# Key transposes moved to the DMA queue, a reworked normalisation schedule, and a reordered attention-to-FFN hand-over with a split final tile

A Trainium2 kernel in raw Bass for eight cores, reviewed for correctness before it was run.

## The reference

~~~python
import numpy as np
import jax
import jax.numpy as jnp
def _softmax(x, axis=-1):
    return jax.nn.softmax(x, axis=axis)
def _gelu(x):
    return jax.nn.gelu(x, approximate=True)
def _silu(x):
    return jax.nn.silu(x)
def _sigmoid(x):
    return jax.nn.sigmoid(x)
def _layernorm(x, axis=-1, eps=1e-5):
    m = jnp.mean(x, axis=axis, keepdims=True)
    v = jnp.var(x, axis=axis, keepdims=True)
    return (x - m) / jnp.sqrt(v + eps)
def _scatter_add(tgt, idx, src, axis=0):
    return tgt.at[idx].add(src)
def _segment_sum(src, seg, n):
    return jax.ops.segment_sum(src, seg, n)
kernel_name = 'mk_sandwich_d1_jaxref_1024_bdba94'
def setup_inputs(seed: int = 0):
    np.random.seed(seed)
    _w = jnp.asarray
    def _L0_attn_setup():
        import jax, jax.numpy as jnp
        import numpy as np
        B, S, H = (8, 2048, 1024)
        key = jax.random.key(seed)
        k1, k2, k3 = jax.random.split(key, 3)
        x = jax.random.normal(k1, (B, S, H), dtype=jnp.float32)
        W_qkv = jax.random.normal(k2, (3 * H, H), dtype=jnp.float32) / np.sqrt(H)
        W_out = jax.random.normal(k3, (H, H), dtype=jnp.float32) / np.sqrt(H)
        return {'x': x, 'W_qkv': W_qkv, 'W_out': W_out}
    _L0_attn_in = _L0_attn_setup()
    def _L0_ffn_setup():
        import jax, jax.numpy as jnp
        import numpy as np
        NUM_EXPERTS = 8
        TOP_K = 2
        key = jax.random.key(seed)
        ks = jax.random.split(key, 4)
        B, S, H, F = (4, 4096, 1024, 4096)
        x = jax.random.normal(ks[0], (B, S, H), dtype=jnp.float32)
        router_w = jax.random.normal(ks[1], (H, NUM_EXPERTS), dtype=jnp.float32) * 0.02
        w1 = jax.random.normal(ks[2], (H, F), dtype=jnp.float32) * 0.02
        b1 = jnp.zeros((F,), dtype=jnp.float32)
        w2 = jax.random.normal(ks[3], (F, H), dtype=jnp.float32) * 0.02
        b2 = jnp.zeros((H,), dtype=jnp.float32)
        return {'x': x, 'router_w': router_w, 'w1': w1, 'b1': b1, 'w2': w2, 'b2': b2}
    _L0_ffn_in = _L0_ffn_setup()
    _d = {
        "L0_attn_x": _L0_attn_in["x"],
        "L0_attn_W_qkv": _L0_attn_in["W_qkv"],
        "L0_attn_W_out": _L0_attn_in["W_out"],
        "L0_ffn_router_w": _L0_ffn_in["router_w"],
        "L0_ffn_w1": _L0_ffn_in["w1"],
        "L0_ffn_b1": _L0_ffn_in["b1"],
        "L0_ffn_w2": _L0_ffn_in["w2"],
        "L0_ffn_b2": _L0_ffn_in["b2"],
    }
    _x0 = _d["L0_attn_x"]
    _d["L0_attn_x"] = jax.random.normal(jax.random.fold_in(jax.random.key(seed), 1), (4, 4096, 1024), dtype=_x0.dtype)
    del _x0
    return _d
def reference(L0_attn_x, L0_attn_W_qkv, L0_attn_W_out, L0_ffn_router_w, L0_ffn_w1, L0_ffn_b1, L0_ffn_w2, L0_ffn_b2):
    def _L0_attn_ref(x, W_qkv, W_out):
        import jax, jax.numpy as jnp
        import numpy as np
        B, S, H = (8, 2048, 1024)
        h = x.shape[-1]
        scale = 1.0 / np.sqrt(h).astype(np.float32)
        y = jnp.einsum('bsh,oh->bso', x, W_qkv).reshape(*x.shape, 3)
        q, k, v = (y[..., 0], y[..., 1], y[..., 2])
        scores = jnp.einsum('bqh,bkh->bqk', q, k) * scale
        attn = jax.nn.softmax(scores, axis=-1)
        ctx = jnp.einsum('bqk,bkh->bqh', attn, v)
        out = jnp.einsum('bsh,oh->bso', ctx, W_out)
        return out
    def _L0_ffn_ref(x, router_w, w1, b1, w2, b2):
        import jax, jax.numpy as jnp
        import numpy as np
        NUM_EXPERTS = 8
        TOP_K = 2
        B, S, H = x.shape
        xt = x.reshape(-1, H)
        router_logits = jnp.matmul(xt, router_w)
        router_probs = jax.nn.softmax(router_logits, axis=-1)
        top_k_probs, top_k_indices = jax.lax.top_k(router_probs, TOP_K)
        top_k_probs = top_k_probs / jnp.sum(top_k_probs, axis=-1, keepdims=True)
        one_hot = jax.nn.one_hot(top_k_indices, NUM_EXPERTS, dtype=xt.dtype)
        combine = jnp.einsum('tk,tke->te', top_k_probs, one_hot)
        expert_out = jnp.matmul(jax.nn.gelu(jnp.matmul(xt, w1) + b1), w2) + b2
        out = expert_out * jnp.sum(combine, axis=-1, keepdims=True)
        return out.reshape(B, S, H)
    x = L0_attn_x
    x = x + _layernorm(_L0_attn_ref(_layernorm(x, axis=-1), L0_attn_W_qkv, L0_attn_W_out), axis=-1)
    x = x + _layernorm(_L0_ffn_ref(_layernorm(x, axis=-1), L0_ffn_router_w, L0_ffn_w1, L0_ffn_b1, L0_ffn_w2, L0_ffn_b2), axis=-1)
    return x
~~~

## The kernel before

This version passed the check below.

~~~python
import numpy as np
import ml_dtypes
import concourse.bass as bass
import concourse.mybir as mybir
from concourse.bass_utils import run_bass_kernel_spmd
F32 = mybir.dt.float32
BF16 = mybir.dt.bfloat16
AF = mybir.ActivationFunctionType
ALU = mybir.AluOpType
AX = mybir.AxisListType.X
H = 1024
HC = 8
TQ = 2048
NQT = 16
NQG = 4
TKV = 4096
NKT = 32
FF = 4096
NFC = 32
ENGINES = ("sync", "gpsimd", "vector", "scalar", "tensor")
SEM_OF = {"vector": "vS", "scalar": "sS", "tensor": "tS", "gpsimd": "gS"}
RING = {"sync": ("ySy", 16), "gpsimd": ("yGp", 24)}
SEM_NAMES = (["vS", "sS", "tS", "gS"]
             + [f"ySy{i}" for i in range(16)]
             + [f"yGp{i}" for i in range(24)])
class Queues:
    def __init__(self):
        self.items = {e: [] for e in ENGINES}
        self.count = {n: 0 for n in SEM_NAMES}
        self.issued = {"sync": 0, "gpsimd": 0}
    def put(self, eng, fn, after=(), sig=True):
        name = SEM_OF[eng] if sig else None
        if sig:
            self.count[name] += 1
        self.items[eng].append((tuple(t for t in after if t), fn, name, 1))
        return (name, self.count[name]) if sig else None
    def dma(self, eng, fn, after=()):
        base, size = RING[eng]
        k = self.issued[eng]
        self.issued[eng] += 1
        name = f"{base}{k % size}"
        turn = [(name, self.count[name])] if self.count[name] else []
        self.count[name] += 16
        self.items[eng].append((tuple(t for t in after if t) + tuple(turn),
                                fn, name, 16))
        return (name, self.count[name])
    def now(self, eng):
        n = SEM_OF[eng]
        return (n, self.count[n]) if self.count[n] else None
    def emit(self, block, sems):
        for eng in ENGINES:
            def body(e, items=self.items[eng]):
                seen = {}
                for after, fn, name, inc in items:
                    for s, v in after:
                        if v > seen.get(s, 0):
                            e.wait_ge(sems[s], v)
                            seen[s] = v
                    ins = fn(e)
                    if name is not None:
                        ins.then_inc(sems[name], inc)
            getattr(block, eng)(body)
def build_program():
    nc = bass.Bass("TRN2", target_bir_lowering=False)
    def dram(name, shape, dt, kind="ExternalInput"):
        return nc.dram_tensor(name, shape, dt, kind=kind).ap()
    xo = dram("xo", [TQ, H], F32)
    xr = dram("xr", [TQ, H], F32)
    wq = dram("wq", [H, H], F32)
    wk = dram("wk", [H, H], F32)
    wv = dram("wv", [H, H], F32)
    wo = dram("wo", [H, H], F32)
    w1 = dram("w1", [H, FF], F32)
    w2 = dram("w2", [FF, H], F32)
    b1r = dram("b1r", [128, 32], F32)
    b2t = dram("b2t", [128, H], F32)
    rwr = dram("rwr", [128, 64], F32)
    idb = dram("idb", [128, 128], BF16)
    y = dram("y", [TQ, H], F32, "ExternalOutput")
    qs = dram("qs", [NQT, 128, H], BF16, "Internal")
    x2s = dram("x2s", [NQT, 128, H], F32, "Internal")
    xns = dram("xns", [TQ, H], BF16, "Internal")
    Q = Queues()
    V = lambda fn, after=(), sig=True: Q.put("vector", fn, after, sig)
    A = lambda fn, after=(), sig=True: Q.put("scalar", fn, after, sig)
    G = lambda fn, after=(), sig=True: Q.put("gpsimd", fn, after, sig)
    DS = lambda o, i, after=(): Q.dma(
        "sync", lambda e, o=o, i=i: e.dma_start(o, i), after)
    DG = lambda o, i, after=(): Q.dma(
        "gpsimd", lambda e, o=o, i=i: e.dma_start(o, i), after)
    DT = lambda o, i, after=(): Q.dma(
        "sync", lambda e, o=o, i=i: e.dma_start_transpose(o, i), after)
    def MM(o, l, m, first, last, after=(), sig=False):
        return Q.put("tensor", lambda e, o=o, l=l, m=m, f=first, s=last:
                     e.matmul(o, l, m, start=f, stop=s), after, sig)
    def TP(o, i, after=(), sig=False):
        return Q.put("tensor", lambda e, o=o, i=i:
                     e.transpose(o, i, ident[:, :]), after, sig)
    KB = 1024
    arena = nc.alloc_sbuf_tensor("arena", [128, 212800], mybir.dt.uint8)
    base = nc.sbuf_base - 212800
    def at(name, cols, dt, off):
        return nc.alloc_sbuf_tensor_at(name, [128, cols], dt,
                                       offset=base + off)
    R1, R2 = 0, 64 * KB
    T1, T2, AM, BM = 128 * KB, 144 * KB, 160 * KB, 176 * KB
    ST, QT, SM = 192 * KB, 200 * KB, 204 * KB
    xnT = at("xnT", HC * TKV, BF16, R1)
    w1b = at("w1b", HC * FF, BF16, R1)
    xn = at("xn", NKT * H, BF16, R2)
    w2b = at("w2b", NFC * H, BF16, R2)
    wqb = at("wqb", HC * H, BF16, T1)
    wkb = at("wkb", HC * H, BF16, T2)
    wvb = at("wvb", HC * H, BF16, T1)
    wob = at("wob", HC * H, BF16, T2)
    am = at("am", HC * H, BF16, AM)
    bm = at("bm", HC * H, BF16, BM)
    qst = [at(f"qst{n}", 4 * H, BF16, o)
           for n, o in enumerate((ST, BM, BM + 8 * KB))]
    pb = [at(f"pb{p}", TKV, BF16, T1 + p * 8 * KB) for p in range(2)]
    pT = [at(f"pT{p}", NKT * 128, BF16, T2 + p * 8 * KB) for p in range(2)]
    xf = [at(f"xf{p}", H, F32, AM + p * 4 * KB) for p in range(3)]
    xnb = [at(f"xnb{p}", H, BF16, AM + 12 * KB + p * 2 * KB) for p in range(2)]
    ub = [at(f"ub{p}", H, BF16, ST + p * 2 * KB) for p in range(2)]
    uT = [at(f"uT{p}", H, BF16, ST + 4 * KB + p * 2 * KB) for p in range(2)]
    qt = [at(f"qt{p}", H, BF16, QT + p * 2 * KB) for p in range(2)]
    x2T = [at(f"x2T{p}", HC * 512, BF16, T1 + p * 8 * KB) for p in range(2)]
    h1 = [at("h1a", 16 * 512, BF16, T2), at("h1b", 16 * 512, BF16, BM)]
    x2r = [at(f"x2r{p}", H, F32, AM + p * 4 * KB) for p in range(2)]
    yt = [at(f"yt{p}", H, F32, AM + 8 * KB + p * 4 * KB) for p in range(2)]
    b2b = at("b2b", H, F32, ST)
    small = [SM]
    def sm(name, cols, dt=F32):
        t = at(name, cols, dt, small[0])
        small[0] += (cols * (4 if dt is F32 else 2) + 31) // 32 * 32
        assert small[0] <= 212800
        return t
    ident = sm("ident", 128, BF16)
    eps = sm("eps", 1)
    mhalf = sm("mhalf", 1)
    b1f = sm("b1f", 32)
    rwb = sm("rwb", 64, BF16)
    st = sm("st", 4 * 12)
    mva = sm("mva", 2 * NKT)
    rsa = sm("rsa", NKT)
    nma = sm("nma", NKT)
    nmx = sm("nmx", 8)
    lsm = sm("lsm", 8)
    esm = sm("esm", 8)
    cfs = sm("cfs", 8)
    lws = sm("lws", 8)
    nmi = sm("nmi", 2)
    lsu = sm("lsu", 2)
    lin = sm("lin", 2)
    st1 = sm("st1", 2 * 12)
    st2 = sm("st2", 2 * 12)
    mv1 = sm("mv1", 2 * 2)
    mv2 = sm("mv2", 2 * 2)
    rs1 = sm("rs1", 2)
    rs2 = sm("rs2", 2)
    nm1 = sm("nm1", 2)
    nm2 = sm("nm2", 2)
    rl = sm("rl", 32)
    rmx = sm("rmx", 4)
    rex = sm("rex", 32)
    rsu = sm("rsu", 4)
    rt8 = sm("rt8", 32)
    rw4 = sm("rw4", 8)
    sc = sm("sc", 2 * 4)
    s2 = sm("s2", 2 * 4)
    ve = sm("ve", 2)
    sr = sm("sr", 2)
    pAll = nc.alloc_psum_tensor("pAll", [128, 4096], F32)
    bank = [pAll[:, b * 512:(b + 1) * 512] for b in range(8)]
    pair = [pAll[:, b * 1024:(b + 1) * 1024] for b in range(4)]
    tbank = [pAll[:, b * 512:(b + 1) * 512].bitcast(BF16) for b in range(8)]
    t_eps = V(lambda e: e.memset(eps[:, :], 1e-5))
    t_mh = V(lambda e: e.memset(mhalf[:, :], -0.5))
    t_id = DS(ident[:, :], idb[:, :])
    t_b1 = DS(b1f[:, :], b1r[:, :])
    t_q, t_k, t_x = [], [[], []], []
    def fetch_x(t):
        src = xo if t < NQT else xr
        row = (t % NQT) * 128
        t_x.append(DG(xn[:, t * H:(t + 1) * H], src[row:row + 128, :]))
    for c in range(HC):
        row = slice(c * 128, (c + 1) * 128)
        t_q.append(DG(wqb[:, c * H:(c + 1) * H], wq[row, :]))
        t_k[0].append(DG(wkb[:, c * H:c * H + 512], wk[row, 0:512]))
    for c in range(HC):
        row = slice(c * 128, (c + 1) * 128)
        t_k[1].append(DG(wkb[:, c * H + 512:(c + 1) * H], wk[row, 512:H]))
        if c in (2, 5, 7):
            fetch_x(len(t_x))
    for t in range(3, NQT):
        fetch_x(t)
    t_ln = [None] * NKT
    t_rs = {}
    units = [[t] for t in range(8)] + [[t, t + 1] for t in range(8, NKT, 2)]
    def columns(u, buf):
        t = units[u]
        return buf[:, t[0]:t[-1] + 1]
    def moments(u):
        t = units[u]
        return mva[:, 2 * t[0]:2 * t[-1] + 2].rearrange("p (t k) -> p t k",
                                                        k=2)
    def stats_x(u):
        agg = []
        for t in units[u]:
            s = (t % 4) * 12
            xt = xn[:, t * H:(t + 1) * H]
            a = V(lambda e, s=s, xt=xt: e.bn_stats(st[:, s:s + 6],
                                                   xt[:, 0:512]), [t_x[t]])
            b = V(lambda e, s=s, xt=xt: e.bn_stats(st[:, s + 6:s + 12],
                                                   xt[:, 512:1024]))
            agg.append(V(lambda e, s=s, t=t: e.bn_aggr(
                mva[:, 2 * t:2 * t + 2], st[:, s:s + 12]), [a, b]))
        mv, r = moments(u), columns(u, rsa)
        a = A(lambda e: e.activation(r, mv[:, :, 1], AF.Ln, bias=eps[:, 0:1]),
              agg + [t_eps])
        t_rs[u] = A(lambda e: e.activation(r, r, AF.Exp, scale=-0.5), [a])
    def apply_x(u):
        mv, r, m = moments(u), columns(u, rsa), columns(u, nma)
        a = V(lambda e: e.scalar_tensor_tensor(m, mv[:, :, 0], -1.0, r,
                                               ALU.mult, ALU.mult), [t_rs[u]])
        for t in units[u]:
            xt = xn[:, t * H:(t + 1) * H]
            t_ln[t] = V(lambda e, xt=xt, t=t: e.tensor_scalar(
                xt, xt, rsa[:, t:t + 1], nma[:, t:t + 1], ALU.mult, ALU.add),
                [a])
    units_done = [0]
    def norm_next():
        u = units_done[0]
        if u < len(units):
            stats_x(u)
        if 0 < u <= len(units):
            apply_x(u - 1)
        units_done[0] += 1
    t_xT = [None] * NKT
    free = {}
    def transpose_x(t):
        b = 6 + t % 2
        for j in range(HC):
            tok = TP(tbank[b][:, j * 128:(j + 1) * 128],
                     xn[:, t * H + j * 128:t * H + (j + 1) * 128],
                     [t_ln[t], t_id, free[b]] if j == 0 else (), j == HC - 1)
        dst = xnT[:, :].rearrange("p (c t) -> p c t", t=TKV)[
            :, :, t * 128:(t + 1) * 128]
        src = tbank[b].rearrange("p (c t) -> p c t", c=HC)
        t_xT[t] = free[b] = A(lambda e: e.copy(dst, src), [tok])
    t_am = [[None] * HC, [None] * HC]
    def am_part(i, half, c, b, aft):
        return MM(bank[b], wqb[:, c * H + i * 128:c * H + (i + 1) * 128],
                  wkb[:, c * H + half * 512:c * H + (half + 1) * 512],
                  c == 0, c == HC - 1, aft, c == HC - 1)
    def am_out(i, half, b, done):
        o = am[:, i * H + half * 512:i * H + (half + 1) * 512]
        if half == 1 or i % 2 == 0:
            t = A(lambda e: e.mul(o, bank[b], 0.03125), [done])
        else:
            t = V(lambda e: e.tensor_scalar(o, bank[b], 0.03125, None,
                                            ALU.mult), [done])
        t_am[half][i] = free[b] = t
    for c in range(HC):
        for i in range(HC):
            tok = am_part(i, 0, c, i, [t_q[c], t_k[0][c]] if i == 0 else ())
            if c == HC - 1:
                am_out(i, 0, i, tok)
    norm_next()
    norm_next()
    for c in range(HC):
        for i in range(4):
            aft = [t_k[1][c]] if i == 0 else []
            if c == 0:
                aft.append(free[i])
            tok = am_part(i, 1, c, i, aft)
            if c == HC - 1:
                am_out(i, 1, i, tok)
    for i in range(4, HC):
        b = i if i < 6 else i - 6
        for c in range(HC):
            tok = am_part(i, 1, c, b, [free[b]] if c == 0 else ())
        t = i - 4
        if t == 0:
            transpose_x(0)
            norm_next()
            am_out(i, 1, b, tok)
        elif t == 1:
            am_out(i, 1, b, tok)
            transpose_x(1)
            norm_next()
        else:
            am_out(i, 1, b, tok)
            if t == 2:
                norm_next()
            transpose_x(t)
    t_amm = tok
    t_v, t_o = [], []
    for c in range(0, HC, 2):
        t_v.append(DG(
            wvb[:, c * H:(c + 2) * H].rearrange("p (c o) -> p c o", c=2),
            wv[c * 128:(c + 2) * 128, :].rearrange("(c p) o -> p c o", p=128),
            [t_amm]))
        t_o.append(DG(
            wob[:, c * H:(c + 2) * H].rearrange("p (c o) -> p c o", c=2),
            wo[c * 128:(c + 2) * 128, :].rearrange("(c p) o -> p c o", p=128),
            [t_amm]))
    for t in range(NQT, NKT):
        fetch_x(t)
    t_rw = DG(rwb[:, :], rwr[:, :])
    t_qs = [None] * NQT
    rot = [2]
    def next_free():
        b = rot[0] % 6
        rot[0] += 1
        return b
    def project_q(g, j, toks):
        b = next_free()
        for i in range(HC):
            aft = []
            if i == 0:
                aft = [free[b]] + t_xT[4 * g:4 * g + 4]
            if g == 0 and j % 4 == 0:
                aft.append(t_am[j // 4][i])
            tok = MM(bank[b], am[:, i * H + j * 128:i * H + (j + 1) * 128],
                     xnT[:, i * TKV + g * 512:i * TKV + (g + 1) * 512],
                     i == 0, i == HC - 1, aft, i == HC - 1)
        o = qst[g % 3][:, :].rearrange("p (k j t) -> p k j t", k=4,
                                       j=HC)[:, :, j]
        s = bank[b].rearrange("p (k t) -> p k t", k=4)
        war = t_qs[4 * (g - 3)] if g >= 3 else None
        free[b] = A(lambda e: e.copy(o, s), [tok, war])
        toks.append(free[b])
    t_bm = []
    def form_b(n):
        hc, half = n // 2, n % 2
        b = next_free()
        for c in range(HC):
            aft = [free[b]] if c == 0 else []
            if n == 0:
                aft += [t_v[c // 2], t_o[c // 2]]
            tok = MM(bank[b], wvb[:, c * H + hc * 128:c * H + (hc + 1) * 128],
                     wob[:, c * H + half * 512:c * H + (half + 1) * 512],
                     c == 0, c == HC - 1, aft, c == HC - 1)
        o = bm[:, hc * H + half * 512:hc * H + (half + 1) * 512]
        free[b] = V(lambda e: e.tensor_copy(o, bank[b]),
                    [tok, t_qs[4], t_qs[8]])
        t_bm.append(free[b])
    norm_at = {0: (0, 0, 1, 2, 4, 6), 1: (0, 2), 3: (0, 2, 4, 6)}
    for g in range(NQG):
        toks = []
        for j in range(HC):
            for k in norm_at.get(g, ()):
                if k == j:
                    norm_next()
            project_q(g, j, toks)
            if j % 2 == 1:
                transpose_x(4 * (g + 1) + j // 2)
        d = DS(qs[4 * g:4 * g + 4].rearrange("k p f -> p k f"),
               qst[g % 3][:, :].rearrange("p (k f) -> p k f", k=4), toks)
        for k in range(4):
            t_qs[4 * g + k] = d
    for n in range(16):
        if n < 5:
            norm_next()
        form_b(n)
        if n < 12:
            transpose_x(20 + n)
    t_bmm = Q.now("tensor")
    t_qt, t_xf = {}, {}
    t_s, t_exp, t_cf, t_resc, t_pT = {}, {}, {}, {}, {}
    t_ctx, t_ub, t_uT, t_out = {}, {}, {}, {}
    t_x2, t_x2s, t_xnb, t_xns = {}, {}, {}, {}
    t_rstd = {}
    pair_free = {}
    out_free = [free[6], free[7]]
    def load_q(i):
        t_qt[i] = DS(qt[i % 2][:, :], qs[i],
                     [t_qs[i], t_s.get((i - 2, 3))])
    def load_x(i):
        t_xf[i] = DG(xf[i % 3][:, :], xo[i * 128:(i + 1) * 128, :],
                     [t_x2s.get(i - 3), t_xnb.get(i - 3), t_qs[NQT - 1]])
    def scores(i, c):
        p = i % 2
        pr = c % 2
        aft = [t_qt[i]]
        if i == 0:
            aft += t_xT[8 * c:8 * c + 8]
        if i == 0 and c < 2:
            aft += [free[2 * pr], free[2 * pr + 1]]
        else:
            aft.append(pair_free[pr])
        for j in range(HC):
            for hf in range(2):
                k = c * 1024 + hf * 512
                tok = MM(bank[2 * pr + hf], qt[p][:, j * 128:(j + 1) * 128],
                         xnT[:, j * TKV + k:j * TKV + k + 512],
                         j == 0, j == HC - 1,
                         aft if j == 0 and hf == 0 else (),
                         j == HC - 1 and hf == 1)
        t_s[(i, c)] = tok
        n = nmx[:, p * 4 + c:p * 4 + c + 1]
        mx = V(lambda e: e.tensor_reduce(n, pair[pr], AX, ALU.max,
                                         negate=True),
               [tok, t_cf.get(i - 2)])
        o = pb[p][:, c * 1024:(c + 1) * 1024]
        l = lsm[:, p * 4 + c:p * 4 + c + 1]
        pair_free[pr] = t_exp[(i, c)] = A(
            lambda e: e.activation(o, pair[pr], AF.Exp, bias=n, accum_out=l),
            [mx, t_bmm, t_cf.get(i - 2), t_pT.get(i - 2)])
    def softmax_tail(i):
        p = i % 2
        sl = slice(p * 4, p * 4 + 4)
        nm_, l_, e_, c_, w_ = (x[:, sl] for x in (nmx, lsm, esm, cfs, lws))
        mi, su, li = (x[:, p:p + 1] for x in (nmi, lsu, lin))
        a = V(lambda e: e.tensor_reduce(mi, nm_, AX, ALU.min),
              [t_exp[(i, 3)]])
        a = A(lambda e: e.activation(e_, nm_, AF.Exp, bias=mi, scale=-1.0),
              [a])
        a = V(lambda e: e.tensor_tensor(w_, e_, l_, ALU.mult), [a])
        a = V(lambda e: e.reduce_sum(su, w_, axis=AX), [a])
        a = V(lambda e: e.reciprocal(li, su), [a])
        t_cf[i] = V(lambda e: e.tensor_scalar(c_, e_, li, None, ALU.mult),
                    [a])
    def rescale(i):
        p = i % 2
        t_resc[i] = []
        for c in range(4):
            o = pb[p][:, c * 1024:(c + 1) * 1024]
            t_resc[i].append(V(lambda e, o=o, c=c: e.tensor_scalar(
                o, o, cfs[:, p * 4 + c:p * 4 + c + 1], None, ALU.mult),
                [t_cf[i]]))
    def transpose_p(i):
        p = i % 2
        t_pT[i] = DT(pT[p][:, :].rearrange("p (b q) -> p b q", q=128),
                     pb[p][:, :], t_resc[i] + [t_ctx.get(i - 2), t_bmm])
    def context(i):
        p = i % 2
        for kb in range(NKT):
            for hf in range(2):
                aft = []
                if hf == 0 and kb == 0:
                    aft = [t_pT[i], t_ub.get(i - 1)]
                    if i == 0:
                        aft += [free[4], free[5]]
                tok = MM(bank[4 + hf], pT[p][:, kb * 128:(kb + 1) * 128],
                         xn[:, kb * H + hf * 512:kb * H + (hf + 1) * 512],
                         kb == 0, kb == NKT - 1, aft,
                         kb == NKT - 1 and hf == 1)
        t_ctx[i] = tok
    def copy_u(i):
        o = ub[i % 2][:, :]
        t_ub[i] = A(lambda e: e.copy(o, pair[2]),
                    [t_ctx[i], t_uT.get(i - 2), t_qs[NQT - 1]])
    def transpose_u(i):
        p = i % 2
        t_uT[i] = DT(uT[p][:, :].rearrange("p (b q) -> p b q", q=128),
                     ub[p][:, :], [t_ub[i], t_out.get(i - 2)])
    def out_proj(i):
        p = i % 2
        for j in range(HC):
            for hf in range(2):
                aft = []
                if j == 0 and hf == 0:
                    aft = [t_uT[i]] + out_free
                    if i == 0:
                        aft += t_bm
                tok = MM(bank[6 + hf], uT[p][:, j * 128:(j + 1) * 128],
                         bm[:, j * H + hf * 512:j * H + (hf + 1) * 512],
                         j == 0, j == HC - 1, aft, j == HC - 1 and hf == 1)
        t_out[i] = tok
    def norm_small(i, src, stt, mv, rs, nm, after):
        p = i % 2
        s = p * 12
        a = V(lambda e: e.bn_stats(stt[:, s:s + 6], src[:, 0:512]), after)
        b = V(lambda e: e.bn_stats(stt[:, s + 6:s + 12], src[:, 512:1024]))
        a = V(lambda e: e.bn_aggr(mv[:, 2 * p:2 * p + 2], stt[:, s:s + 12]),
              [a, b])
        r = rs[:, p:p + 1]
        a = A(lambda e: e.activation(r, mv[:, 2 * p + 1:2 * p + 2], AF.Ln,
                                     bias=eps[:, 0:1]), [a])
        a = A(lambda e: e.activation(r, r, AF.Exp, scale=-0.5), [a])
        return V(lambda e: e.scalar_tensor_tensor(
            nm[:, p:p + 1], mv[:, 2 * p:2 * p + 1], -1.0, r,
            ALU.mult, ALU.mult), [a])
    def finish_a(i):
        p = i % 2
        x = xf[i % 3][:, :]
        a = norm_small(i, pair[3], st1, mv1, rs1, nm1, [t_out[i]])
        a = A(lambda e: e.activation(x, x, AF.Identity, bias=nm1[:, p:p + 1]),
              [a, t_xf[i]])
        t_x2[i] = V(lambda e: e.scalar_tensor_tensor(
            x, pair[3], rs1[:, p:p + 1], x, ALU.mult, ALU.add), [a])
        out_free[:] = [t_x2[i]]
        t_x2s[i] = DG(x2s[i], x, [t_x2[i]])
    def finish_b(i):
        p = i % 2
        x = xf[i % 3][:, :]
        o = xnb[p][:, :]
        a = norm_small(i, x, st2, mv2, rs2, nm2, [t_x2[i]])
        t_xnb[i] = A(lambda e: e.activation(
            o, x, AF.Identity, bias=nm2[:, p:p + 1], scale=rs2[:, p:p + 1]),
            [a, t_xns.get(i - 2)])
        t_xns[i] = DG(xns[i * 128:(i + 1) * 128, :], o, [t_xnb[i]])
    t_x2T, t_w1, t_w2, t_f1 = {}, [], [], {}
    def load_x2T(g):
        war = [t_pT[NQT - 2 + g]] if g < 2 else [t_f1[(g - 2, NFC - 1)]]
        t_x2T[g] = DT(x2T[g % 2][:, :].rearrange("p (c t) -> p c t", t=512),
                      xns[g * 512:(g + 1) * 512, :],
                      [t_xns[4 * g + k] for k in range(4)] + war)
    def load_w1():
        for n in range(8):
            t_w1.append(DG(
                w1b[:, :].rearrange("p (c f) -> p c f", f=FF)[
                    :, :, n * 512:(n + 1) * 512],
                w1[:, n * 512:(n + 1) * 512].rearrange("(c p) f -> p c f",
                                                       p=128),
                [t_s[(NQT - 1, n // 2)]]
                + ([t_x2T[0]] if n < 2
                   else [t_pT[NQT - 1], t_uT[NQT - 2]])))
    def load_w2():
        for n in range(8):
            t_w2.append(DG(
                w2b[:, n * 4 * H:(n + 1) * 4 * H].rearrange(
                    "p (c o) -> p c o", c=4),
                w2[n * 512:(n + 1) * 512, :].rearrange("(c p) o -> p c o",
                                                       p=128),
                [t_ctx[NQT - 1]]))
    load_q(0)
    load_q(1)
    load_x(0)
    load_x(1)
    for c in range(4):
        scores(0, c)
    softmax_tail(0)
    rescale(0)
    transpose_p(0)
    for i in range(NQT - 1):
        last = i == NQT - 2
        if i >= 1:
            copy_u(i - 1)
            transpose_u(i - 1)
        if last:
            load_x2T(0)
        scores(i + 1, 0)
        scores(i + 1, 1)
        scores(i + 1, 2)
        if i >= 1 and not last:
            out_proj(i - 1)
            finish_a(i - 1)
        scores(i + 1, 3)
        if i + 2 < NQT:
            load_q(i + 2)
        if i >= 1 and not last:
            finish_b(i - 1)
        if i + 2 < NQT:
            load_x(i + 2)
        softmax_tail(i + 1)
        rescale(i + 1)
        context(i)
        transpose_p(i + 1)
    copy_u(NQT - 2)
    transpose_u(NQT - 2)
    load_w1()
    out_proj(NQT - 3)
    finish_a(NQT - 3)
    finish_b(NQT - 3)
    context(NQT - 1)
    load_w2()
    out_proj(NQT - 2)
    finish_a(NQT - 2)
    finish_b(NQT - 2)
    t_h1, t_f2, t_y, t_ys, t_x2r, t_s2 = ({} for _ in range(6))
    f_free = {0: t_exp[(NQT - 1, 2)], 1: t_exp[(NQT - 1, 2)],
              2: t_exp[(NQT - 1, 3)], 3: t_exp[(NQT - 1, 3)]}
    o_free = {}
    t_b2 = None
    slot = [0]
    def next_bank():
        b = slot[0] % 4
        slot[0] += 1
        return b
    def ffn1(g, fc):
        b = next_bank()
        aft = [f_free[b], t_w1[fc // 4], t_x2T[g]]
        for j in range(HC):
            tok = MM(bank[b], w1b[:, j * FF + fc * 128:j * FF + (fc + 1) * 128],
                     x2T[g % 2][:, j * 512:(j + 1) * 512],
                     j == 0, j == HC - 1, aft if j == 0 else (), j == HC - 1)
        t_f1[(g, fc)] = tok
        o = h1[fc // 16][:, (fc % 16) * 512:(fc % 16 + 1) * 512]
        war = [t_ctx[NQT - 1], t_out.get(NQT - 1)] if g == 0 else []
        f_free[b] = t_h1[(g, fc)] = A(
            lambda e: e.activation(o, bank[b], AF.Gelu_apprx_tanh,
                                   bias=b1f[:, fc:fc + 1]),
            [tok, t_b1] + war)
    def router(g):
        q = g % 2
        b = next_bank()
        for k in range(4):
            for j in range(HC):
                tok = MM(bank[b][:, k * 8:(k + 1) * 8],
                         x2T[q][:, j * 512 + k * 128:j * 512 + (k + 1) * 128],
                         rwb[:, j * 8:(j + 1) * 8], j == 0, j == HC - 1,
                         [f_free[b], t_rw] if k == 0 and j == 0 else (),
                         k == 3 and j == HC - 1)
        v4 = lambda x: x.rearrange("p (t k) -> p t k", k=8)
        wide = lambda x: x.unsqueeze(2).to_broadcast([128, 4, 8])
        lg, ex = v4(rl[:, :]), v4(rex[:, :])
        a = V(lambda e: e.tensor_reduce(rmx[:, :], v4(bank[b][:, 0:32]), AX,
                                        ALU.max), [tok, t_s2.get(g - 1)])
        a = V(lambda e: e.tensor_tensor(lg, v4(bank[b][:, 0:32]),
                                        wide(rmx[:, :]), ALU.subtract), [a])
        f_free[b] = a
        a = A(lambda e: e.activation(rex[:, :], rl[:, :], AF.Exp), [a])
        a = V(lambda e: e.tensor_reduce(rsu[:, :], ex, AX, ALU.add), [a])
        a = V(lambda e: e.reciprocal(rsu[:, :], rsu[:, :]), [a])
        a = V(lambda e: e.tensor_tensor(lg, ex, wide(rsu[:, :]), ALU.mult),
              [a])
        tops = []
        for k in range(4):
            tops.append(V(lambda e, k=k: e.max(rt8[:, k * 8:(k + 1) * 8],
                                               rl[:, k * 8:(k + 1) * 8]), [a]))
        t8 = v4(rt8[:, :])
        a = V(lambda e: e.tensor_tensor(rsu[:, :], t8[:, :, 0], t8[:, :, 1],
                                        ALU.add), tops)
        a = V(lambda e: e.reciprocal(rsu[:, :], rsu[:, :]), [a])
        a0 = V(lambda e: e.tensor_tensor(rw4[:, 0:4], t8[:, :, 0], rsu[:, :],
                                         ALU.mult), [a])
        a1 = V(lambda e: e.tensor_tensor(rw4[:, 4:8], t8[:, :, 1], rsu[:, :],
                                         ALU.mult), [a])
        s = sc[:, q * 4:(q + 1) * 4]
        z = s2[:, q * 4:(q + 1) * 4]
        a = V(lambda e: e.tensor_tensor(s, rw4[:, 0:4], rw4[:, 4:8], ALU.add),
              [a0, a1])
        t_s2[g] = V(lambda e: e.tensor_tensor(z, s, s, ALU.mult), [a])
    def ffn2_part(g, k, pr, fc, hf):
        aft = [t_h1[(g, fc)]]
        if g == 0:
            aft.append(t_w2[fc // 4])
        if fc == 0:
            aft.append(o_free.get(pr))
            if pr < 2:
                aft += [f_free[2 * pr], f_free[2 * pr + 1]]
        l = h1[fc // 16][:, (fc % 16) * 512 + k * 128:
                         (fc % 16) * 512 + (k + 1) * 128]
        return MM(bank[2 * pr + hf], l,
                  w2b[:, fc * H + hf * 512:fc * H + (hf + 1) * 512],
                  fc == 0, fc == NFC - 1, aft, fc == NFC - 1)
    def ffn2(g, ks, prs):
        for fc in range(NFC):
            for k, pr in zip(ks, prs):
                for hf in range(2):
                    t_f2[(4 * g + k, hf)] = ffn2_part(g, k, pr, fc, hf)
    def ffn2_by_halves(g, k, pr):
        for hf in range(2):
            for fc in range(NFC):
                t_f2[(4 * g + k, hf)] = ffn2_part(g, k, pr, fc, hf)
    def load_x2r(t):
        war = [t_y.get(t - 2)]
        if t < 2:
            war += [t_x2s[13 + x] for x in range(3)] + [t_xnb[15]]
        t_x2r[t] = DG(x2r[t % 2][:, :], x2s[t], war + [t_x2s[t]])
    def finish_y(g, k, pr, cuts=(0, 1024)):
        t = 4 * g + k
        p = t % 2
        x, o = x2r[p], yt[p]
        parts = [slice(a, b) for a, b in zip(cuts[:-1], cuts[1:])]
        war = [t_x2s[15], t_xns[15], t_xns[14]] if t < 2 else t_ys[t - 2]
        s = p * 12
        st_done = []
        for n, c in enumerate(parts):
            a = V(lambda e, c=c: e.tensor_tensor(
                o[:, c], pair[pr][:, c], b2b[:, c], ALU.add),
                [t_f2[(t, (c.stop - 1) // 512)], t_b2] + war)
            for h in range(c.start // 512, c.stop // 512):
                st_done.append(V(lambda e, h=h: e.bn_stats(
                    st1[:, s + 6 * h:s + 6 * h + 6],
                    o[:, h * 512:(h + 1) * 512]), [a]))
        o_free[pr] = a
        if pr < 2:
            f_free[2 * pr] = f_free[2 * pr + 1] = a
        a = V(lambda e: e.bn_aggr(mv1[:, 2 * p:2 * p + 2], st1[:, s:s + 12]),
              st_done)
        mean, var = mv1[:, 2 * p:2 * p + 1], mv1[:, 2 * p + 1:2 * p + 2]
        q = (g % 2) * 4 + k
        v_, r_, n_ = (x_[:, p:p + 1] for x_ in (ve, sr, nm1))
        a = V(lambda e: e.tensor_scalar(v_, var, s2[:, q:q + 1], 1e-5,
                                        ALU.mult, ALU.add), [a, t_s2[g]])
        a = G(lambda e: e.tensor_tensor(rs1[:, p:p + 1], v_, mhalf[:, :],
                                        ALU.pow), [a, t_mh])
        a = V(lambda e: e.tensor_scalar(r_, rs1[:, p:p + 1], sc[:, q:q + 1],
                                        None, ALU.mult), [a])
        t_n = V(lambda e: e.scalar_tensor_tensor(n_, mean, -1.0, r_, ALU.mult,
                                                 ALU.mult), [a])
        t_ys[t] = []
        for c in parts:
            a = A(lambda e, c=c: e.activation(x[:, c], x[:, c], AF.Identity,
                                              bias=n_), [t_n, t_x2r[t]])
            t_y[t] = V(lambda e, c=c: e.scalar_tensor_tensor(
                o[:, c], o[:, c], r_, x[:, c], ALU.mult, ALU.add), [a])
            t_ys[t].append(DS(y[t * 128:(t + 1) * 128, c], o[:, c],
                              [t_y[t]]))
    copy_u(NQT - 1)
    transpose_u(NQT - 1)
    for fc in range(14):
        ffn1(0, fc)
    out_proj(NQT - 1)
    finish_a(NQT - 1)
    finish_b(NQT - 1)
    t_b2 = DS(b2b[:, :], b2t[:, :], [t_out[NQT - 1], t_uT[NQT - 1]])
    o_free = {2: t_ub[NQT - 1], 3: t_x2[NQT - 1]}
    for g in range(4):
        if g + 1 < 4:
            load_x2T(g + 1)
        for fc in range(14 if g == 0 else 0, 20):
            ffn1(g, fc)
        router(g)
        for fc in range(20, NFC):
            ffn1(g, fc)
        load_x2r(4 * g)
        load_x2r(4 * g + 1)
        if g == 0:
            ffn2(0, (0, 1), (2, 3))
            for k in range(2):
                finish_y(0, k, 2 + k)
                load_x2r(k + 2)
            for k in (2, 3):
                ffn2(0, (k,), (k - 2,))
                finish_y(0, k, k - 2)
            continue
        for k in range(4):
            pr = 2 + k % 2
            if g == 3 and k == 3:
                ffn2_by_halves(g, k, pr)
                finish_y(g, k, pr, (0, 512, 1024))
            else:
                ffn2(g, (k,), (pr,))
                finish_y(g, k, pr)
            if k < 2:
                load_x2r(4 * g + k + 2)
    ends = [(n, v) for n, v in Q.count.items() if n[0] == "y" and v]
    Q.put("sync", lambda e: e.nop(), ends, sig=False)
    sems = {n: nc.alloc_semaphore(n) for n in SEM_NAMES}
    with nc.Block("init") as b0:
        for n, eng in enumerate(ENGINES):
            def clear(e, own=SEM_NAMES[n::len(ENGINES)]):
                for s in own:
                    e.sem_clear(sems[s])
            getattr(b0, eng)(clear)
    with nc.Block() as block:
        Q.emit(block, sems)
    return nc
def _prep_inputs(L0_attn_x, L0_attn_W_qkv, L0_attn_W_out, L0_ffn_router_w,
                 L0_ffn_w1, L0_ffn_b1, L0_ffn_w2, L0_ffn_b2):
    f32 = np.float32
    x = np.ascontiguousarray(np.asarray(L0_attn_x, dtype=f32))
    Wqkv = np.asarray(L0_attn_W_qkv, dtype=f32)
    Wout = np.asarray(L0_attn_W_out, dtype=f32)
    rw = np.asarray(L0_ffn_router_w, dtype=f32)
    w1 = np.ascontiguousarray(np.asarray(L0_ffn_w1, dtype=f32))
    w2 = np.ascontiguousarray(np.asarray(L0_ffn_w2, dtype=f32))
    b1 = np.asarray(L0_ffn_b1, dtype=f32)
    b2 = np.asarray(L0_ffn_b2, dtype=f32)
    wq_ = np.ascontiguousarray(Wqkv[0::3, :])
    wk_ = np.ascontiguousarray(Wqkv[1::3, :])
    wv_ = np.ascontiguousarray(Wqkv[2::3, :])
    wo_ = np.ascontiguousarray(Wout.T)
    b1r = np.ascontiguousarray(b1.reshape(32, 128).T)
    b2t = np.ascontiguousarray(np.broadcast_to(b2, (128, H)))
    rwr = np.ascontiguousarray(rw.reshape(8, 128, 8).transpose(1, 0, 2)
                               .reshape(128, 64))
    idb = np.eye(128, dtype=ml_dtypes.bfloat16)
    shared = dict(wq=wq_, wk=wk_, wv=wv_, wo=wo_, w1=w1, w2=w2,
                  b1r=b1r, b2t=b2t, rwr=rwr, idb=idb)
    in_maps = []
    for c in range(8):
        b, h = c // 2, c % 2
        m = dict(shared)
        m["xo"] = np.ascontiguousarray(x[b, h * TQ:(h + 1) * TQ, :])
        m["xr"] = np.ascontiguousarray(x[b, (1 - h) * TQ:(2 - h) * TQ, :])
        in_maps.append(m)
    return in_maps
def kernel(L0_attn_x, L0_attn_W_qkv, L0_attn_W_out, L0_ffn_router_w,
           L0_ffn_w1, L0_ffn_b1, L0_ffn_w2, L0_ffn_b2):
    in_maps = _prep_inputs(L0_attn_x, L0_attn_W_qkv, L0_attn_W_out,
                           L0_ffn_router_w, L0_ffn_w1, L0_ffn_b1,
                           L0_ffn_w2, L0_ffn_b2)
    nc = build_program()
    res = run_bass_kernel_spmd(nc, in_maps, core_ids=list(range(8)))
    out = np.empty((4, 4096, 1024), dtype=np.float32)
    for c in range(8):
        b, h = c // 2, c % 2
        out[b, h * TQ:(h + 1) * TQ, :] = res.results[c]["y"]
    return out
~~~

## The change

The change takes the 16 key tiles that only this core's attention reads (t >= 16) off TensorE and transposes them with DMA straight from the normalised `xn` into `xnT`. Normalisation steps are re-spaced to match, and the `bm` evacuation goes to ScalarE. At the end of attention, the first FFN matmuls and weight loads start earlier, around the last context and output projections. The last two attention tiles use VectorE and a GpSimd `pow` in place of ScalarE Ln/Exp, so ScalarE can stay on Gelu. The last output tile is centred on VectorE while the `pow` runs, which shortens the tail.

~~~diff
--- before.py
+++ after.py
@@ -193,8 +193,12 @@
         if c in (2, 5, 7):
             fetch_x(len(t_x))
     for t in range(3, NQT):
         fetch_x(t)
+    t_xT = [None] * NKT
+    def keys(t):
+        return xnT[:, :].rearrange("p (c t) -> p c t", t=TKV)[
+            :, :, t * 128:(t + 1) * 128]
     t_ln = [None] * NKT
     t_rs = {}
     units = [[t] for t in range(8)] + [[t, t + 1] for t in range(8, NKT, 2)]
     def columns(u, buf):
@@ -227,26 +231,30 @@
             xt = xn[:, t * H:(t + 1) * H]
             t_ln[t] = V(lambda e, xt=xt, t=t: e.tensor_scalar(
                 xt, xt, rsa[:, t:t + 1], nma[:, t:t + 1], ALU.mult, ALU.add),
                 [a])
+            if t >= NQT:
+                t_xT[t] = DT(keys(t), xt, [t_ln[t]])
     units_done = [0]
+    applied = [0]
+    def norm_apply():
+        if applied[0] < units_done[0]:
+            apply_x(applied[0])
+            applied[0] += 1
     def norm_next():
         u = units_done[0]
-        if u < len(units):
-            stats_x(u)
-        if 0 < u <= len(units):
-            apply_x(u - 1)
+        stats_x(u)
+        if applied[0] < u:
+            norm_apply()
         units_done[0] += 1
-    t_xT = [None] * NKT
     free = {}
     def transpose_x(t):
         b = 6 + t % 2
         for j in range(HC):
             tok = TP(tbank[b][:, j * 128:(j + 1) * 128],
                      xn[:, t * H + j * 128:t * H + (j + 1) * 128],
                      [t_ln[t], t_id, free[b]] if j == 0 else (), j == HC - 1)
-        dst = xnT[:, :].rearrange("p (c t) -> p c t", t=TKV)[
-            :, :, t * 128:(t + 1) * 128]
+        dst = keys(t)
         src = tbank[b].rearrange("p (c t) -> p c t", c=HC)
         t_xT[t] = free[b] = A(lambda e: e.copy(dst, src), [tok])
     t_am = [[None] * HC, [None] * HC]
     def am_part(i, half, c, b, aft):
@@ -284,16 +292,12 @@
         if t == 0:
             transpose_x(0)
             norm_next()
             am_out(i, 1, b, tok)
-        elif t == 1:
+        else:
+            if t != 2:
+                norm_next()
             am_out(i, 1, b, tok)
-            transpose_x(1)
-            norm_next()
-        else:
-            am_out(i, 1, b, tok)
-            if t == 2:
-                norm_next()
             transpose_x(t)
     t_amm = tok
     t_v, t_o = [], []
     for c in range(0, HC, 2):
@@ -342,31 +346,32 @@
             tok = MM(bank[b], wvb[:, c * H + hc * 128:c * H + (hc + 1) * 128],
                      wob[:, c * H + half * 512:c * H + (half + 1) * 512],
                      c == 0, c == HC - 1, aft, c == HC - 1)
         o = bm[:, hc * H + half * 512:hc * H + (half + 1) * 512]
-        free[b] = V(lambda e: e.tensor_copy(o, bank[b]),
-                    [tok, t_qs[4], t_qs[8]])
+        free[b] = A(lambda e: e.copy(o, bank[b]), [tok, t_qs[4], t_qs[8]])
         t_bm.append(free[b])
-    norm_at = {0: (0, 0, 1, 2, 4, 6), 1: (0, 2), 3: (0, 2, 4, 6)}
+    norm_at = {0: (0, 1, 2, 6), 1: (0, 3, 6), 3: (2, 4, 6)}
     for g in range(NQG):
         toks = []
         for j in range(HC):
             for k in norm_at.get(g, ()):
                 if k == j:
                     norm_next()
+            if g == 2 and j == 0:
+                norm_apply()
             project_q(g, j, toks)
-            if j % 2 == 1:
+            if j % 2 == 1 and g < 3:
                 transpose_x(4 * (g + 1) + j // 2)
         d = DS(qs[4 * g:4 * g + 4].rearrange("k p f -> p k f"),
                qst[g % 3][:, :].rearrange("p (k f) -> p k f", k=4), toks)
         for k in range(4):
             t_qs[4 * g + k] = d
     for n in range(16):
-        if n < 5:
+        if n in (1, 3, 5, 7, 9):
             norm_next()
+        elif n == 10:
+            norm_apply()
         form_b(n)
-        if n < 12:
-            transpose_x(20 + n)
     t_bmm = Q.now("tensor")
     t_qt, t_xf = {}, {}
     t_s, t_exp, t_cf, t_resc, t_pT = {}, {}, {}, {}, {}
     t_ctx, t_ub, t_uT, t_out = {}, {}, {}, {}
@@ -468,28 +473,43 @@
                 tok = MM(bank[6 + hf], uT[p][:, j * 128:(j + 1) * 128],
                          bm[:, j * H + hf * 512:j * H + (hf + 1) * 512],
                          j == 0, j == HC - 1, aft, j == HC - 1 and hf == 1)
         t_out[i] = tok
+    def rstd_gp(i, mv, r, after):
+        p = i % 2
+        a = V(lambda e: e.tensor_scalar(ve[:, p:p + 1],
+                                        mv[:, 2 * p + 1:2 * p + 2], 1e-5,
+                                        None, ALU.add), after)
+        return G(lambda e: e.tensor_tensor(r, ve[:, p:p + 1], mhalf[:, :],
+                                           ALU.pow), [a, t_mh])
     def norm_small(i, src, stt, mv, rs, nm, after):
         p = i % 2
         s = p * 12
         a = V(lambda e: e.bn_stats(stt[:, s:s + 6], src[:, 0:512]), after)
         b = V(lambda e: e.bn_stats(stt[:, s + 6:s + 12], src[:, 512:1024]))
         a = V(lambda e: e.bn_aggr(mv[:, 2 * p:2 * p + 2], stt[:, s:s + 12]),
               [a, b])
         r = rs[:, p:p + 1]
-        a = A(lambda e: e.activation(r, mv[:, 2 * p + 1:2 * p + 2], AF.Ln,
-                                     bias=eps[:, 0:1]), [a])
-        a = A(lambda e: e.activation(r, r, AF.Exp, scale=-0.5), [a])
+        if i >= NQT - 2:
+            a = rstd_gp(i, mv, r, [a])
+        else:
+            a = A(lambda e: e.activation(r, mv[:, 2 * p + 1:2 * p + 2], AF.Ln,
+                                         bias=eps[:, 0:1]), [a])
+            a = A(lambda e: e.activation(r, r, AF.Exp, scale=-0.5), [a])
         return V(lambda e: e.scalar_tensor_tensor(
             nm[:, p:p + 1], mv[:, 2 * p:2 * p + 1], -1.0, r,
             ALU.mult, ALU.mult), [a])
     def finish_a(i):
         p = i % 2
         x = xf[i % 3][:, :]
         a = norm_small(i, pair[3], st1, mv1, rs1, nm1, [t_out[i]])
-        a = A(lambda e: e.activation(x, x, AF.Identity, bias=nm1[:, p:p + 1]),
-              [a, t_xf[i]])
+        if i >= NQT - 2:
+            a = V(lambda e: e.tensor_scalar(x, x, nm1[:, p:p + 1], None,
+                                            ALU.add), [a, t_xf[i]])
+        else:
+            a = A(lambda e: e.activation(x, x, AF.Identity,
+                                         bias=nm1[:, p:p + 1]),
+                  [a, t_xf[i]])
         t_x2[i] = V(lambda e: e.scalar_tensor_tensor(
             x, pair[3], rs1[:, p:p + 1], x, ALU.mult, ALU.add), [a])
         out_free[:] = [t_x2[i]]
         t_x2s[i] = DG(x2s[i], x, [t_x2[i]])
@@ -497,28 +517,29 @@
         p = i % 2
         x = xf[i % 3][:, :]
         o = xnb[p][:, :]
         a = norm_small(i, x, st2, mv2, rs2, nm2, [t_x2[i]])
-        t_xnb[i] = A(lambda e: e.activation(
-            o, x, AF.Identity, bias=nm2[:, p:p + 1], scale=rs2[:, p:p + 1]),
-            [a, t_xns.get(i - 2)])
+        if i >= NQT - 2:
+            t_xnb[i] = V(lambda e: e.tensor_scalar(
+                o, x, rs2[:, p:p + 1], nm2[:, p:p + 1], ALU.mult, ALU.add),
+                [a, t_xns.get(i - 2)])
+        else:
+            t_xnb[i] = A(lambda e: e.activation(
+                o, x, AF.Identity, bias=nm2[:, p:p + 1],
+                scale=rs2[:, p:p + 1]), [a, t_xns.get(i - 2)])
         t_xns[i] = DG(xns[i * 128:(i + 1) * 128, :], o, [t_xnb[i]])
     t_x2T, t_w1, t_w2, t_f1 = {}, [], [], {}
     def load_x2T(g):
         war = [t_pT[NQT - 2 + g]] if g < 2 else [t_f1[(g - 2, NFC - 1)]]
         t_x2T[g] = DT(x2T[g % 2][:, :].rearrange("p (c t) -> p c t", t=512),
                       xns[g * 512:(g + 1) * 512, :],
                       [t_xns[4 * g + k] for k in range(4)] + war)
-    def load_w1():
-        for n in range(8):
-            t_w1.append(DG(
-                w1b[:, :].rearrange("p (c f) -> p c f", f=FF)[
-                    :, :, n * 512:(n + 1) * 512],
-                w1[:, n * 512:(n + 1) * 512].rearrange("(c p) f -> p c f",
-                                                       p=128),
-                [t_s[(NQT - 1, n // 2)]]
-                + ([t_x2T[0]] if n < 2
-                   else [t_pT[NQT - 1], t_uT[NQT - 2]])))
+    def load_w1(n, after):
+        t_w1.append(DG(
+            w1b[:, :].rearrange("p (c f) -> p c f", f=FF)[
+                :, :, n * 512:(n + 1) * 512],
+            w1[:, n * 512:(n + 1) * 512].rearrange("(c p) f -> p c f", p=128),
+            [t_s[(NQT - 1, n // 2)], after]))
     def load_w2():
         for n in range(8):
             t_w2.append(DG(
                 w2b[:, n * 4 * H:(n + 1) * 4 * H].rearrange(
@@ -558,19 +579,8 @@
         softmax_tail(i + 1)
         rescale(i + 1)
         context(i)
         transpose_p(i + 1)
-    copy_u(NQT - 2)
-    transpose_u(NQT - 2)
-    load_w1()
-    out_proj(NQT - 3)
-    finish_a(NQT - 3)
-    finish_b(NQT - 3)
-    context(NQT - 1)
-    load_w2()
-    out_proj(NQT - 2)
-    finish_a(NQT - 2)
-    finish_b(NQT - 2)
     t_h1, t_f2, t_y, t_ys, t_x2r, t_s2 = ({} for _ in range(6))
     f_free = {0: t_exp[(NQT - 1, 2)], 1: t_exp[(NQT - 1, 2)],
               2: t_exp[(NQT - 1, 3)], 3: t_exp[(NQT - 1, 3)]}
     o_free = {}
@@ -587,10 +597,15 @@
             tok = MM(bank[b], w1b[:, j * FF + fc * 128:j * FF + (fc + 1) * 128],
                      x2T[g % 2][:, j * 512:(j + 1) * 512],
                      j == 0, j == HC - 1, aft if j == 0 else (), j == HC - 1)
         t_f1[(g, fc)] = tok
+        return lambda: gelu(g, fc, b, tok)
+    def gelu(g, fc, b, tok):
         o = h1[fc // 16][:, (fc % 16) * 512:(fc % 16 + 1) * 512]
-        war = [t_ctx[NQT - 1], t_out.get(NQT - 1)] if g == 0 else []
+        war = []
+        if g == 0:
+            war = [t_ctx[NQT - 2] if fc < 8 else t_ctx[NQT - 1]
+                   if fc < 16 else t_out[NQT - 1]]
         f_free[b] = t_h1[(g, fc)] = A(
             lambda e: e.activation(o, bank[b], AF.Gelu_apprx_tanh,
                                    bias=b1f[:, fc:fc + 1]),
             [tok, t_b1] + war)
@@ -688,37 +703,64 @@
         a = V(lambda e: e.tensor_scalar(v_, var, s2[:, q:q + 1], 1e-5,
                                         ALU.mult, ALU.add), [a, t_s2[g]])
         a = G(lambda e: e.tensor_tensor(rs1[:, p:p + 1], v_, mhalf[:, :],
                                         ALU.pow), [a, t_mh])
+        centred = []
+        if len(parts) > 1:
+            centred = [V(lambda e, c=c: e.tensor_scalar(
+                o[:, c], o[:, c], mean, None, ALU.subtract), st_done)
+                for c in parts]
         a = V(lambda e: e.tensor_scalar(r_, rs1[:, p:p + 1], sc[:, q:q + 1],
                                         None, ALU.mult), [a])
-        t_n = V(lambda e: e.scalar_tensor_tensor(n_, mean, -1.0, r_, ALU.mult,
-                                                 ALU.mult), [a])
+        if not centred:
+            t_n = V(lambda e: e.scalar_tensor_tensor(
+                n_, mean, -1.0, r_, ALU.mult, ALU.mult), [a])
+            a = A(lambda e: e.activation(x[:, :], x[:, :], AF.Identity,
+                                         bias=n_), [t_n, t_x2r[t]])
         t_ys[t] = []
         for c in parts:
-            a = A(lambda e, c=c: e.activation(x[:, c], x[:, c], AF.Identity,
-                                              bias=n_), [t_n, t_x2r[t]])
             t_y[t] = V(lambda e, c=c: e.scalar_tensor_tensor(
-                o[:, c], o[:, c], r_, x[:, c], ALU.mult, ALU.add), [a])
+                o[:, c], o[:, c], r_, x[:, c], ALU.mult, ALU.add),
+                [a, t_x2r[t]] + centred)
             t_ys[t].append(DS(y[t * 128:(t + 1) * 128, c], o[:, c],
                               [t_y[t]]))
+    load_w1(0, t_pT[NQT - 2])
+    load_w1(1, t_x2T[0])
+    load_w1(2, t_x2T[0])
+    copy_u(NQT - 2)
+    transpose_u(NQT - 2)
+    for n in range(3, 8):
+        load_w1(n, t_uT[NQT - 2])
+    out_proj(NQT - 3)
+    finish_a(NQT - 3)
+    finish_b(NQT - 3)
+    for fc in range(4):
+        ffn1(0, fc)()
+    context(NQT - 1)
+    load_w2()
     copy_u(NQT - 1)
     transpose_u(NQT - 1)
-    for fc in range(14):
-        ffn1(0, fc)
+    out_proj(NQT - 2)
+    finish_a(NQT - 2)
+    finish_b(NQT - 2)
+    for fc in range(4, 16):
+        ffn1(0, fc)()
+    held = [ffn1(0, fc) for fc in (16, 17, 18)]
     out_proj(NQT - 1)
+    for h in held:
+        h()
     finish_a(NQT - 1)
     finish_b(NQT - 1)
     t_b2 = DS(b2b[:, :], b2t[:, :], [t_out[NQT - 1], t_uT[NQT - 1]])
     o_free = {2: t_ub[NQT - 1], 3: t_x2[NQT - 1]}
     for g in range(4):
         if g + 1 < 4:
             load_x2T(g + 1)
-        for fc in range(14 if g == 0 else 0, 20):
-            ffn1(g, fc)
+        for fc in range(19 if g == 0 else 0, 22):
+            ffn1(g, fc)()
         router(g)
-        for fc in range(20, NFC):
-            ffn1(g, fc)
+        for fc in range(22, NFC):
+            ffn1(g, fc)()
         load_x2r(4 * g)
         load_x2r(4 * g + 1)
         if g == 0:
             ffn2(0, (0, 1), (2, 3))
~~~

## The check

The check is the build for the chip, then a run in the instruction-level simulator with its race detector on. The run must end, and the outputs must be finite and agree with the reference within bounds. The ways it can end:

A. it passes
B. a data race: two accesses to the same memory (SBUF, PSUM or DRAM) that nothing orders, a PSUM bank conflict among them
C. a semaphore race: a wait that different increments can meet, or an increment or clear that is not ordered with a wait and can change what the wait sees
D. deadlock or hang: instructions wait on each other for ever, whether the build finds the cycle, the simulator stops, or the run times out
E. NaN or inf turns up in an output or on the way
F. wrong values: finite, but they differ from the reference by more than the check allows
G. a read of memory that was never written or still holds another tile's data, or an access out of bounds
H. the build refuses the kernel: no space, an operand or instruction that the hardware rules do not allow, or a check of the builder such as low-precision accumulation
I. the chip stops the program with an error

## The review, before the run

**Normalisation schedule.** A skipped `apply_x` would leave `t_ln[t]` as None, and `put` drops None silently, so this was counted.
- `norm_next` now calls `stats_x(u)` with no bound. The calls are 2, then 3 (t = 0, 1, 3), then 4 + 3 + 3 in the g loop, then 5 in the form_b loop. That makes 20, equal to `len(units)`.
- Tiles 0–3 are applied before their `transpose_x`. In g=0, units 4, 5, 6, 7 are applied at j = 0, 1, 2, 6, and their transposes come at j = 1, 3, 5, 7.
- In g=1, units 8, 9, 10 are applied at j = 0, 3, 6. The extra `norm_apply` at g=2, j=0 covers tiles 14 and 15.
- Unit 12 only gets its statistics at g=3, j=2 and is applied at j=4. The `norm_apply` at n == 10 finishes unit 19. All 32 entries of `t_xT` are set before `scores(0, c)` reads them.

**DMA transposes.** `DT(keys(t), xt, [t_ln[t]])` reads bf16 [128,1024] and writes [128,8,128] with a middle step of 4096 elements.
- The index order matches the existing `uT` transfer. The destination's middle step and both row pitches are new.
- The dtype, the partition count and the 256-byte start fit the constraints in the Trainium skill's "DMA: Bandwidth & Descriptors".
- All transposes are issued from sync, so no second transposing stream exists.
- Writes go to tokens 2048 and up, while `project_q` reads tokens 0–2047. `scores(0, 2)` and `scores(0, 3)` wait on the DMA tokens. The later `w1b` and `w2b` overwrites follow through TensorE.

**Deadlock.** Every wait names a token created earlier in program order, and each engine keeps that order, so no cycle can form. The ring's `turn` wait still keeps two DMAs from sharing a semaphore in flight.

**PSUM banks.** Banks 6 and 7 end with transposes 14 and 15, and `out_free` takes those tokens. Banks 0–5 rotate through `free[b]`, now released by ScalarE in `form_b`. The held matmuls use slots 16–18, banks 0–2. Their gelus update `f_free` before slot 19 takes bank 3, and the router takes bank 2 at slot 22 after gelu 18.

**h1 over pT and bm.** Each `fc` takes 1 KB of h1. So fc 0–7 covers `pT[0]` (last read by `t_ctx[14]`), fc 8–15 covers `pT[1]` (`t_ctx[15]`), and fc 16 up covers `bm` (`t_out[15]`). The conditional in `gelu` matches, and each token exists when it is evaluated.

**w1 over xnT.** Chunk n replaces tokens 512n to 512n+511, and `t_s[(15, n//2)]` covers those reads. The second argument only paces the load. `t_w1` stays in index order.

**ScalarE work moved to V and G.**
- `rs2[1]` was last read by ScalarE in `t_xnb[13]`. GpSimd already waited for that token when it issued `xns[13]`.
- VectorE rewrites `nm2[1]` after `t_out[15]`. TensorE reached that point only after early gelus that follow `t_xnb[13]` on ScalarE.
- `ve` is rewritten only after VectorE has waited on the GpSimd result.
- `load_x2r` waits on `t_xnb[15]`, now a VectorE token. The ScalarE read of `xf[1]` is still ordered through the `xns[13]` wait.
- `yt[0]` over `xf[2]` names `t_x2s[15]` but not `t_x2s[14]`. That is unchanged from the version that passed, with the same queue order.

**Split last tile.** `centred` lists only `st_done`, yet reads `mean` from `bn_aggr`. The preceding `v_` op on VectorE already waited for `bn_aggr`, so the value has landed. The result (o − mean)·r + x equals the old formula. `x` is now raw `x2r`, guarded by `t_x2r[t]`.

**Numerics.** DMA transposition is exact, and (var + eps)^−0.5 by `pow` was already in use.

**Least trust:** the strided destination of the new DMA transpose, in the builder's acceptance and in the detector's footprint for it.

Chances: A 81%, B 6%, C 1%, D 2%, E 1%, F 3%, G 1%, H 4%, I 1%.

Forecast: A.

## The result

The version passed the check. It also gave the right result on a Trainium2 chip.

## An earlier try

An earlier version of this change failed with a data race:

~~~text
RaceCondition: Single-core race (core 0)
WRITE(xn_45) without proper synchronization with prior op READ(xn_45) which is PE instruction #153, but this WRITE is only synchronized with PE instructions through #112.
Prior Instruction I-3486 :  PE Matmult out=[dt.bfloat16@pAll_set+7168:[[8192, 128], [1, 128]]] in=[dt.bfloat16@ident_80_set:[[128, 128], [1, 128]], dt.bfloat16@xn_45_set+3072:[[32768, 128], [1, 128]]] start_tensor_calc=True stop_tensor_calc=True is_transpose=True tile_size=(128, 128) tile_position=(0, 0) 
Current Instruction I-1009 : DVE TensorScalarPtr out=[dt.bfloat16@xn_45_set+3072:[[32768, 128], [1, 1024]]] in=[dt.bfloat16@xn_45_set+3072:[[32768, 128], [1, 1024]], dt.float32@rsa_87_set+3:[[32, 128], [1, 1]], dt.float32@nma_88_set+3:[[32, 128], [1, 1]]] op0=AluOpType.mult reverse0=False op1=AluOpType.add reverse1=False apply_transpose=False is_tensor_scalar_addr=False is_scalar_tensor_tensor=False is_tensor_tensor_scan=False negate_second_output=False  update:S[vS]++1
~~~

From that version to this one:

~~~diff
--- before.py
+++ after.py
@@ -294,7 +294,7 @@
             norm_next()
             am_out(i, 1, b, tok)
         else:
-            if t == 1:
+            if t != 2:
                 norm_next()
             am_out(i, 1, b, tok)
             transpose_x(t)
@@ -349,7 +349,7 @@
         o = bm[:, hc * H + half * 512:hc * H + (half + 1) * 512]
         free[b] = A(lambda e: e.copy(o, bank[b]), [tok, t_qs[4], t_qs[8]])
         t_bm.append(free[b])
-    norm_at = {0: (0, 0, 1, 2, 6), 1: (0, 3, 6), 3: (2, 4, 6)}
+    norm_at = {0: (0, 1, 2, 6), 1: (0, 3, 6), 3: (2, 4, 6)}
     for g in range(NQG):
         toks = []
         for j in range(HC):
~~~

## Which parts matter

Each of these was run through the same check:

- the change without its part at lines 247 to 349 (from `dst = xnT[:, :].rearrange("p (c t) -> p c t", t=TKV)[`) of the kernel before: was refused by the build ("IndexError: list index out of range /   line 837, in kernel: nc = build_program() /   line 376, in build_program: norm_next()")

## Why

**Normalisation order.** This is the riskiest place, and runs decide it. `put` drops empty tokens with `tuple(t for t in after if t)`. A `transpose_x(t)` written before `apply_x` has set `t_ln[t]` therefore loses its wait without any message. The in-place write in `apply_x` waits only on `[a]` and names no TensorE token, so the order rests on the apply coming first in the code.

The earlier try shows that slip. Two `norm_next` calls before the loop, then those at t = 0 and t = 1, apply units 0, 1 and 2. With `if t == 1:`, nothing applied unit 3 before `transpose_x(3)`. The report fits: `xn_45_set+3072` is column 3 × 1024, `rsa_87_set+3` is tile 3, and `pAll_set+7168` is bank 7 = 6 + 3 % 2. VectorE's later write was unordered with that read.

`if t != 2:` adds a call at t = 3, which applies unit 3 before the transpose. One of the two zeros in `norm_at[0]` goes in exchange. Units 4 to 7 are then applied at j = 0, 1, 2, 6, ahead of transposes at j = 1, 3, 5, 7. Units 8 to 10 follow in g = 1. `norm_apply()` at g = 2 gives tiles 14 and 15.

**The number of calls.** `stats_x(u)` is now unguarded, and `units` has 8 + 12 = 20 entries. The new schedule makes 2 + 3 + 4 + 3 + 3 + 5 = 20 calls. The run without the part at lines 247 to 349 kept the old schedule up to the `form_b` loop and the new one inside it, 2 + 3 + 6 + 2 + 4 + 5 = 22. Its 21st call, at n = 7 of the `form_b` loop, asks for `units[20]`, hence `IndexError`. With too few calls, some `t_xT` entries would stay None and `scores` would lose waits (not run).

**DMA transposes.** `t_xT[t] = DT(keys(t), xt, [t_ln[t]])` follows the last write of that tile. `aft += t_xT[8 * c:8 * c + 8]` makes TensorE wait for it. `context`, the `w1b` loads over `xnT` and the `w2b` loads over `xn` come after TensorE work that is past this wait. Without that line, `scores` would name no token of the key transposes (not run).

**Early FFN over attention buffers.** Each `fc` writes 1 KB of h1. Entries 0 to 7 lie on `pT[0]` and 8 to 15 on `pT[1]`. Their matmuls stand after `context(14)` and `context(15)` respectively, so each gelu's own `tok` already orders it.

From 16 up, h1 lies on `bm`, which `out_proj(15)` reads after the held matmuls. For the held gelus, 16 to 18, `t_out[NQT - 1]` is essential; from 19 on the matmuls stand after `out_proj(15)` again. Calling the held gelus at once would look up a key not yet stored and stop the build (not run).

**Statistics moved off ScalarE.** For tiles 14 and 15, GpSimd writes `rs2` and VectorE writes `nm2`, which ScalarE read two tiles earlier. GpSimd waited for that `t_xnb` before issuing the `xns` store, and its `pow` comes later in its queue. VectorE's write of `nm2` waits on the `pow`. The same store wait orders ScalarE's read of `xf[1]` before the `x2r[1]` load, now that `t_xnb[15]` is a VectorE token.

**Last tile.** The `centred` operations read `mean` after the `v_` operation on the same engine waited for `bn_aggr`. (o − mean)·r + x equals the old form. Each output piece waits on `[a, t_x2r[t]] + centred`.

**Not settled.** Only the normalisation schedule was tested by failing runs. The other places rest on the pass and on reading the code.

## On a chip

The run on a Trainium2 chip also gave the right result, so these are points a simulator pass alone would leave open. The Trainium skill's "DMA: Bandwidth & Descriptors" says that DMA transposes in flight from two streams can corrupt each other silently; in the code every DMA transpose is issued from sync, so there is only one stream. `yt[0]` overwrites `xf[2]` without naming `t_x2s[14]`; the same page says that, within one queue of one DMA engine, a later completion implies that earlier reads have finished, which supports relying on `t_x2s[15]`, a store of the same shape on the same queue.

## The review in hindsight

The review forecast A and was right. The deciding step was its first: it noted that `put` drops None, then counted every `norm_next` call and, for tiles 0 to 7, set the applies against their transposes. "Tiles 0–3 are applied before their `transpose_x`" is exactly the property the earlier try broke, and "makes 20, equal to `len(units)`" is the one the run with a part left out broke.

Three places were closed less tightly than the code allows. The argument for `nm2[1]` goes through TensorE and the early gelus; a shorter one is that VectorE waits on GpSimd's `pow`, which follows GpSimd's wait for `t_xnb`. Slot 0, used by tile 14, was not spelled out for `rs2` or `nm2`, though the same path covers it.

For `yt[0]` over `xf[2]` the review leaned on "unchanged from the version that passed, with the same queue order". That does not say why the queue order makes the earlier read finish first.

The place given least trust, the strided destination of the DMA transpose, was accepted by the builder and the detector and came out right on the chip.

## What to carry to other kernels

Where a helper silently drops missing tokens, moving a producer call past its consumer removes a wait instead of raising an error. After any change of schedule, list for each tile the code position of the producer and of the first consumer, and check that the producer comes first. When a bound check is removed from a step function, count its calls over all loops against the length of its list; the helper and its schedule must change together.
